# A change to a kernel

A Trainium2 kernel in Tile. Each change is traced through the code before it is run; then its result is given, and at the end why.

## The inputs

From the reference program:

~~~python
kernel_name = 'mk_cond_resid_d4_seqx_r4_9d0153'
~~~

The reference program's inputs, by name, type and shape:

~~~text
x: float32 [32, 64, 1024]
itok_B_78_3631: int32 [32]
itok_B_0_15: int32 [32]
itok_B_1_14: int32 [32]
itok_B_2_6: int32 [32]
L0_cond_log_dt: float32 [64]
L0_cond_C: float32 [64, 64, 2]
L0_cond_log_A_real: float32 [64, 64]
L0_cond_A_imag: float32 [64, 64]
L0_cond_D: float32 [64]
L1_cond_weight: float32 [16, 1024, 1024]
L2_cond_weight: float32 [16, 1024, 1024]
L3_cond_W_gate: float32 [2752, 1024]
L3_cond_W_up: float32 [2752, 1024]
L3_cond_W_down: float32 [1024, 2752]
L3_cond_A_gate: float32 [1, 16, 16, 1024]
L3_cond_B_gate: float32 [1, 16, 2752, 16]
L3_cond_A_up: float32 [1, 16, 16, 1024]
L3_cond_B_up: float32 [1, 16, 2752, 16]
L3_cond_A_down: float32 [1, 16, 16, 2752]
L3_cond_B_down: float32 [1, 16, 1024, 16]
~~~

## The kernel

This version passes the check below. Parts that the changes do not touch are left out, as marked.

~~~python
import math
from contextlib import ExitStack
import concourse.bass as bass
import concourse.tile as tile
from concourse import mybir
from concourse._compat import with_exitstack
F32 = mybir.dt.float32
F32R = mybir.dt.float32r
I32 = mybir.dt.int32
AF = mybir.ActivationFunctionType
ALU = mybir.AluOpType
SP = mybir.EngineType.SP
P = 128
B, H, L = 32, 64, 1024
NS = 64
KT = L // P
F = 2752
FT = F // P
TAIL = F - FT * P
R = 16
NE = 16
GB = 4
GT = GB * H
NG = B // GB
CHUNKS = (4, 8, 8, 8, 4)
TMAX = max(CHUNKS) * H
BLOCKS = (5, 4, 4, 4, 4)
NB = len(BLOCKS)
BMAX = max(BLOCKS)
FIRST = tuple(sum(BLOCKS[:k]) for k in range(NB))
ADW = BMAX * P
NQ = FT // 2 + 1
HG = 8
LQ = 32
KROW = P + L
TWO_PI = 2.0 * math.pi
MAGIC = 1.5 * 2.0**23
# ... lines 38 to 40 left out
LN2_HI = 0.693359375
LN2_LO = math.log(2.0) - LN2_HI
PI_IN = 3.1415925
CO_LVAL = 0
CO_PHI = CO_LVAL + 2 * LQ
CO_SGN = CO_PHI + 4
CO_POS = CO_SGN + 1
CO_GU = CO_POS + KT
CO_AD = CO_GU + 1
CO_BD = CO_AD + 1
CO_Q = CO_BD + 2
CO_K = CO_Q + NQ
CO_ID = CO_K + NB
CO_BM = CO_ID + P
CO_N = CO_BM + GT
@with_exitstack
def kernel_body(
    ctx: ExitStack,
    tc: tile.TileContext,
    consts: bass.AP,
    xt: bass.AP,
    xf: bass.AP,
    ssm: bass.AP,
    lens: bass.AP,
    ids: bass.AP,
    ids_lora: bass.AP,
# ... lines 67 to 76 left out
):
    nc = tc.nc
    starts = [sum(CHUNKS[:c]) for c in range(len(CHUNKS))]
    n_chunks = len(CHUNKS)
    cpool = ctx.enter_context(tc.tile_pool(name="cpool", bufs=1))
    xpool = ctx.enter_context(tc.tile_pool(name="xpool", bufs=2))
    wpool = ctx.enter_context(tc.tile_pool(name="wpool", bufs=W_BUFS))
    apool = ctx.enter_context(tc.tile_pool(name="apool", bufs=2))
    psum = ctx.enter_context(
        tc.tile_pool(name="psum", bufs=6, space=bass.MemoryType.PSUM)
    )
    psumy = ctx.enter_context(
        tc.tile_pool(name="psumy", bufs=1, space=bass.MemoryType.PSUM)
    )
    dram = ctx.enter_context(
        tc.tile_pool(name="dram", bufs=1, space=bass.MemoryType.DRAM)
    )
    def ps_tile(name):
        return psum.tile([P, 512], F32, tag="ps", name=name)
    cst = cpool.tile([P, CO_N], F32, tag="cst", name="cst")
    nc.sync.dma_start(cst, consts)
    ident = cst[:, CO_ID : CO_ID + P]
    bmask = cst[:, CO_BM : CO_BM + GT]
    def col(i):
        return cst[:, i : i + 1]
    ids_sb = cpool.tile([1, 2 * B], I32, tag="ids", name="ids_sb")
    nc.sync.dma_start(ids_sb, ids)
    il = cpool.tile([P, NG + n_chunks], I32, tag="il", name="il")
    nc.sync.dma_start(il, ids_lora)
    rows_gu = cpool.tile([P, NG], I32, tag="rgu", name="rows_gu")
    rows_bgu = cpool.tile([P, NG, NQ], I32, tag="rbgu", name="rows_bgu")
    rows_bd = cpool.tile([P, NG], I32, tag="rbd", name="rows_bd")
    rows_ad = cpool.tile([P, n_chunks, NB], I32, tag="rad", name="rows_ad")
    def lora_rows():
        gf = cpool.tile([P, NG], F32, tag="gf", name="gf")
        nc.vector.tensor_scalar(gf, il[:, :NG], float(R), col(CO_GU), ALU.mult, ALU.add)
        nc.vector.tensor_copy(rows_gu, gf)
        for g in range(NG):
            nc.vector.tensor_scalar(
                rows_bgu[:, g, :], cst[:, CO_Q : CO_Q + NQ], gf[:, g : g + 1], None, ALU.add
            )
        nc.vector.tensor_scalar(
            rows_bd, il[:, :NG], col(CO_BD), col(CO_BD + 1), ALU.mult, ALU.add
        )
        cf = cpool.tile([P, n_chunks], F32, tag="cf", name="cf")
        nc.vector.tensor_scalar(cf, il[:, NG:], float(R), col(CO_AD), ALU.mult, ALU.add)
        for c in range(n_chunks):
            nc.vector.tensor_scalar(
                rows_ad[:, c, :], cst[:, CO_K : CO_K + NB], cf[:, c : c + 1], None, ALU.add
            )
    xs = {}
    def x_tile(c):
        xs[c] = xpool.tile([P, KT, CHUNKS[c] * H], F32, tag="x", name=f"x{c}")
        return xs[c]
    def split(src, n, name):
        hi = wpool.tile([P, L], F32R, tag="hi", name=f"hi_{name}")
        lo = wpool.tile([P, L], F32R, tag="lo", name=f"lo_{name}")
        nc.scalar.copy(hi[:, :n], src)
        nc.vector.tensor_tensor(lo[:, :n], src, hi[:, :n], ALU.subtract)
        return hi, lo
    def load(src, n, name):
        raw = wpool.tile([P, L], F32, tag="raw", name=f"raw_{name}", bufs=RAW_BUFS)
        dst = raw[:, :n]
        if len(src.shape) == 3:
            dst = dst.rearrange("p (a b) -> p a b", a=src.shape[1])
        return raw, nc.sync.dma_start(dst, src)
    loads = []
    def adapter(w, layer, b):
        c = max(i for i in range(n_chunks) if starts[i] <= b)
        lo_col = (b - starts[c]) * H
        name = f"a{layer}_{b}"
        st = {}
        def begin():
            with ExitStack() as after:
                if len(loads) > 3:
                    after.enter_context(tc.issue_after(loads[-4]))
                st["e"] = nc.values_load(
                    ids_sb[0:1, layer * B + b : layer * B + b + 1],
                    engines=[SP],
                    min_val=0,
                    max_val=NE - 1,
                )
            cols = xs[c][:, :, lo_col : lo_col + H]
            hl = apool.tile([P, KT, 2, H], F32R, tag="hl", name=f"hl_{name}")
            nc.scalar.copy(hl[:, :, 0, :], cols)
            nc.vector.tensor_tensor(hl[:, :, 1, :], cols, hl[:, :, 0, :], ALU.subtract)
            st["hl"] = hl
            st["y"] = psumy.tile([P, L], F32, tag="y", name=f"y_{name}")
        def step(kt):
            if kt == 0:
                begin()
            raw, ld = load(
                w[bass.ds(st["e"], 1), :, kt * L : (kt + 1) * L].rearrange("e p f -> p (e f)"),
                L,
                f"{name}_{kt}",
            )
            if kt == KT - 1:
                loads.append(ld.ins)
            for part, wt in enumerate(split(raw, L, f"{name}_{kt}")):
                for o in range(2):
                    nc.tensor.matmul(
                        st["y"][:, o * 512 : (o + 1) * 512],
                        st["hl"][:, kt, :, :].rearrange("p s t -> p (s t)"),
                        wt[:, o * 512 : (o + 1) * 512],
                        start=(kt == 0 and part == 0),
                        stop=(kt == KT - 1 and part == 1),
                    )
            if kt == KT - 1:
                st["ysb"] = []
                for o in range(2):
                    ysb = apool.tile([P, 512], F32, tag="ysb", name=f"ysb_{name}_{o}", bufs=YSB_BUFS)
                    nc.scalar.copy(ysb, st["y"][:, o * 512 : (o + 1) * 512])
                    st["ysb"].append(ysb)
        def end():
            for o in range(2):
                ps = ps_tile(f"py_{name}_{o}")
                for i in range(4):
                    nc.tensor.transpose(
                        ps[:, i * P : (i + 1) * P],
                        st["ysb"][o][:, i * P : (i + 1) * P],
                        ident,
                    )
                pv = ps.rearrange("p (k s t) -> p k s t", k=4, s=2)
                cols = xs[c][:, 4 * o : 4 * o + 4, lo_col : lo_col + H]
                nc.vector.tensor_tensor(cols, pv[:, :, 0, :], cols, ALU.add)
                nc.vector.tensor_tensor(cols, pv[:, :, 1, :], cols, ALU.add)
        return [lambda kt=kt: step(kt) for kt in range(KT)], end
    def adapters(c):
        n = CHUNKS[c]
        order = []
        for i in range(n + 1):
            if i < n:
                order.append((w1, 0, starts[c] + i))
            if i > 0:
                order.append((w2, 1, starts[c] + i - 1))
        ready = None
        for w, layer, b in order:
            steps, end = adapter(w, layer, b)
            for i, s in enumerate(steps):
                s()
                if i == 1 and ready is not None:
                    ready()
                    ready = None
                yield
            if layer == 1 and b == starts[c] + n - 1:
                end()
            else:
                ready = end
    def ffn_pools():
        return ctx.enter_context(tc.tile_pool(name="fpool", bufs=1))
    def gather(table, index, width, tag, name, bufs):
        t = fpool.tile([P, width], F32, tag=tag, name=name, bufs=bufs)
        nc.gpsimd.indirect_dma_start(
            out=t,
            out_offset=None,
            in_=table,
            in_offset=bass.IndirectOffsetOnAxis(ap=index, axis=0),
        )
        return t
    def ffn(c):
        T = CHUNKS[c] * H
        G = T // GT
        g0 = starts[c] // GB
        x_c = xs[c]
        fhi = fpool.tile([P, KT, TMAX], F32R, tag="fhi", name=f"fhi_{c}")
        flo = fpool.tile([P, KT, TMAX], F32R, tag="flo", name=f"flo_{c}")
        for b in range(CHUNKS[c]):
            cols = slice(b * H, (b + 1) * H)
            nc.scalar.copy(fhi[:, :, cols], x_c[:, :, cols])
            nc.vector.tensor_tensor(
                flo[:, :, cols], x_c[:, :, cols], fhi[:, :, cols], ALU.subtract
            )
        def gcols(g):
            return slice(g * GT, (g + 1) * GT)
        lora = []
        for g in range(G):
            name = f"{c}_{g}"
            raw = gather(agu, rows_gu[:, g0 + g : g0 + g + 1], L, "gr", f"agu_{name}", 3)
            ahi = wpool.tile([P, L], F32R, tag="hi", name=f"aguh_{name}")
            alo = wpool.tile([P, L], F32R, tag="lo", name=f"agul_{name}")
            for q in range(0, KT, 4):
                ps = ps_tile(f"pa_{name}_{q}")
                for i in range(4):
                    nc.tensor.transpose(
# ... lines 261 to 277 left out
            tm = fpool.tile([P, GT], F32, tag="tm", name=f"tm_{name}")
            thi = fpool.tile([P, GT], F32R, tag=f"thi{g}", name=f"thi_{name}")
            tlo = fpool.tile([P, GT], F32R, tag=f"tlo{g}", name=f"tlo_{name}")
            tg = fpool.tile([P, GT], F32R, tag=f"tg{g}", name=f"tg_{name}")
            tu = fpool.tile([P, GT], F32R, tag=f"tu{g}", name=f"tu_{name}")
# ... lines 283 to 291 left out
        def bgu_piece(q):
            pieces = []
            for g in range(G):
# ... lines 295 to 298 left out
                sg = fpool.tile([P, 2 * P], F32R, tag=f"sg{g}", name=f"sg_{name}")
                su = fpool.tile([P, 2 * P], F32R, tag=f"su{g}", name=f"su_{name}")
# ... lines 301 to 305 left out
            return pieces
        def project(ps, hi, lo, n=P):
            for kt in range(KT):
                s = slice(kt * P, kt * P + n)
                for i, (wt, xx) in enumerate(((hi, fhi), (hi, flo), (lo, fhi))):
                    nc.tensor.matmul(
                        ps[:, :T],
                        wt[:, s],
                        xx[:, kt, :T],
                        start=(kt == 0 and i == 0),
                        stop=False,
                    )
        def lora_up(ps, g, pairs):
            for i, (wt, tt_) in enumerate(pairs):
                nc.tensor.matmul(
                    ps[:, gcols(g)], wt, tt_, start=False, stop=(g == G - 1 and i == len(pairs) - 1)
                )
        def down_rows(k):
            nj = BLOCKS[k] + (k == NB - 1)
            raw = gather(ad, rows_ad[:, c, k : k + 1], ADW, "gr", f"ad_{c}_{k}", 3)
            t = fpool.tile([P, BMAX, 2, 2, 64], F32R, tag="ads", name=f"ads_{c}_{k}")
# ... lines 327 to 345 left out
        acc = fpool.tile([P, TMAX], F32, tag="acc", name=f"acc_{c}")
        bts = bgu_piece(0)
        for k in range(NB):
            act = [
                fpool.tile([P, BMAX, TMAX], F32R, tag=f"act{i}", name=f"act{i}_{c}_{k}")
# ... lines 351 to 353 left out
            def gated(gate, up, n, ahi, alo, name):
                sg = fpool.tile([P, TMAX], F32, tag="sg", name=f"sgm_{name}", bufs=2)
                nc.scalar.activation(sg[:n, :T], gate, AF.Sigmoid)
                nc.vector.tensor_tensor(sg[:n, :T], sg[:n, :T], gate, ALU.mult)
                nc.vector.tensor_tensor(sg[:n, :T], sg[:n, :T], up, ALU.mult)
                nc.scalar.copy(ahi, sg[:n, :T])
                nc.vector.tensor_tensor(alo, sg[:n, :T], ahi, ALU.subtract)
# ... lines 361 to 391 left out
            if k == NB - 1:
# ... lines 393 to 397 left out
                for g in range(G):
                    thi, tlo, _, _ = lora[g]
                    sg, su = bts[g]
                    bh = fpool.tile([P, P], F32R, tag=f"bh{g}", name=f"bh_{c}_{g}")
                    bl = fpool.tile([P, P], F32R, tag=f"bl{g}", name=f"bl_{c}_{g}")
# ... lines 403 to 410 left out
                up = fpool.tile([P, TMAX], F32, tag="sg", name=f"upt_{c}", bufs=2)
# ... lines 412 to 440 left out
            if k == NB - 1:
                td = fpool.tile([P, TMAX], F32, tag="sg", name=f"td_{c}", bufs=2)
# ... lines 443 to 457 left out
            for ht in range(KT):
# ... lines 459 to 477 left out
                if k == NB - 1:
                    for g in range(G):
                        bh = fpool.tile(
                            [P, P], F32R, tag=f"bdh{g}", name=f"bdh_{c}_{ht}_{g}", bufs=2
                        )
                        bl = fpool.tile(
                            [P, P], F32R, tag=f"bdl{g}", name=f"bdl_{c}_{ht}_{g}", bufs=2
                        )
                        src = bdr[g][:, ht * P : (ht + 1) * P]
                        nc.scalar.copy(bh, src)
                        nc.vector.tensor_tensor(bl, src, bh, ALU.subtract)
                        lora_up(
                            ps,
# ... lines 491 to 495 left out
                        )
                nc.vector.tensor_tensor(x_c[:, ht, :], ps[:, :T], x_c[:, ht, :], ALU.add)
                if k == NB - 1:
                    nc.scalar.dma_start(
                        out[:, ht, starts[c] * H : starts[c] * H + T], x_c[:, ht, :]
                    )
                yield
    n_steps = 1 + 2 * FT + 1 + NB * KT
    spilled = convolution(tc, cst, xt, xf, ssm, lens, x_tile, ps_tile, dram, lora_rows, starts)
    for _ in adapters(0):
        pass
    fpool = ffn_pools()
    for c in range(n_chunks):
        other = iter(())
        n_other = 0
        if c + 1 < n_chunks:
            if c + 1 in spilled:
                nc.sync.dma_start(x_tile(c + 1), spilled[c + 1])
            other = adapters(c + 1)
            n_other = CHUNKS[c + 1] * 2 * KT
        done = 0
        for i, _ in enumerate(ffn(c)):
            want = min(n_other, (i + 1) * n_other // (n_steps - 2))
            while done < want:
                next(other)
                done += 1
        for _ in other:
            pass
RAW_BUFS = 6
W_BUFS = 5
YSB_BUFS = 2
def convolution(tc, cst, xt, xf, ssm, lens, x_tile, ps_tile, dram, lora_rows, starts):
    nc = tc.nc
    with ExitStack() as ctx:
        s1 = ctx.enter_context(tc.tile_pool(name="s1", bufs=1))
        s2 = ctx.enter_context(tc.tile_pool(name="s2", bufs=2))
        par = s1.tile([P, 6, H], F32, tag="par", name="par")
        nc.sync.dma_start(par, ssm)
        ln = s1.tile([P, B], I32, tag="len", name="ln")
        nc.sync.dma_start(ln, lens.partition_broadcast(P))
        aim, cre, cim, dskip = (par[:, i, :] for i in range(2, 6))
        n_small = [0]
        def small():
            n_small[0] += 1
            return s1.tile([P, H], F32, tag=f"sm{n_small[0]}", name=f"sm{n_small[0]}")
        def col(i):
            return cst[:, i : i + 1]
        def tt(o, a, b, op):
            nc.vector.tensor_tensor(o, a, b, op)
            return o
        def sine(theta, phi, turns, new):
            k, r = new("k"), new("r")
            nc.vector.tensor_scalar(k, theta, 1.0 / TWO_PI, turns, ALU.mult, ALU.add)
            nc.vector.tensor_scalar(k, k, MAGIC, MAGIC, ALU.add, ALU.subtract)
            nc.vector.scalar_tensor_tensor(r, k, -C1, theta, ALU.mult, ALU.add)
            nc.vector.scalar_tensor_tensor(r, k, -C2, r, ALU.mult, ALU.add)
            nc.vector.scalar_tensor_tensor(r, k, -C3, r, ALU.mult, ALU.add)
            nc.vector.tensor_scalar(r, r, phi, PI_IN, ALU.add, ALU.min)
            nc.vector.tensor_scalar(r, r, -PI_IN, None, ALU.max)
            s = new("s")
            nc.scalar.activation(s, r, AF.Sin)
            return s
        def exponential(v):
            n = v.shape[1]
            def new(name, dtype=F32):
                return s1.tile([P, n], dtype, tag=f"ex{name}", name=f"ex{name}")
            k, r, q, e = new("k"), new("r"), new("q"), new("e", I32)
            nc.vector.tensor_scalar(k, v, 1.0 / math.log(2.0), MAGIC, ALU.mult, ALU.add)
            nc.vector.tensor_scalar(k, k, MAGIC, -126.0, ALU.subtract, ALU.max)
            nc.vector.tensor_scalar(k, k, 127.0, None, ALU.min)
            nc.vector.scalar_tensor_tensor(r, k, -LN2_HI, v, ALU.mult, ALU.add)
            nc.vector.scalar_tensor_tensor(r, k, -LN2_LO, r, ALU.mult, ALU.add)
            nc.vector.tensor_scalar(q, r, 1.0 / math.factorial(8), None, ALU.mult)
            for i in range(7, 0, -1):
                nc.vector.scalar_tensor_tensor(
                    q, q, 1.0 / math.factorial(i), r, ALU.add, ALU.mult
                )
            nc.vector.tensor_scalar(e, k, 127.0, None, ALU.add)
            nc.vector.tensor_scalar(e, e, 23, None, ALU.logical_shift_left)
            nc.vector.scalar_tensor_tensor(
                k, q, 1.0, e.bitcast(F32), ALU.add, ALU.mult
            )
            return k
        x, y = small(), small()
        ex = exponential(par[:, 0:2, :].rearrange("p i h -> p (i h)"))
        dt, ea = ex[:, :H], ex[:, H:]
        nc.vector.scalar_tensor_tensor(x, ea, -1.0, dt, ALU.mult, ALU.mult)
        tt(y, aim, dt, ALU.mult)
        t, em, ep = small(), small(), small()
        nc.scalar.activation(t, x, AF.Tanh, scale=0.5)
        nc.vector.tensor_scalar(em, t, -1.0, 1.0, ALU.mult, ALU.add)
        nc.vector.reciprocal(em, em)
        nc.vector.scalar_tensor_tensor(em, t, 2.0, em, ALU.mult, ALU.mult)
        nc.vector.tensor_scalar(ep, em, 1.0, None, ALU.add)
        yh = small()
        nc.vector.tensor_scalar(yh, y, 0.5, None, ALU.mult)
        sh = sine(yh, 0.0, 0.0, lambda _: small())
        ch = sine(yh, math.pi / 2, 0.25, lambda _: small())
        zr, zi, u = small(), small(), small()
        nc.vector.scalar_tensor_tensor(u, ep, 2.0, sh, ALU.mult, ALU.mult)
        tt(zi, u, ch, ALU.mult)
        tt(u, u, sh, ALU.mult)
        tt(zr, em, u, ALU.subtract)
        nr, ni, v = small(), small(), small()
        tt(nr, zr, cre, ALU.mult)
        tt(v, zi, cim, ALU.mult)
        tt(nr, nr, v, ALU.subtract)
        tt(ni, zr, cim, ALU.mult)
        tt(v, zi, cre, ALU.mult)
        tt(ni, ni, v, ALU.add)
        den, w, ctr, cti = small(), small(), small(), small()
        tt(den, ea, ea, ALU.mult)
        tt(w, aim, aim, ALU.mult)
        tt(den, den, w, ALU.add)
        nc.vector.reciprocal(den, den)
        nc.vector.tensor_scalar(den, den, col(CO_SGN), None, ALU.mult)
        tt(ctr, ni, aim, ALU.mult)
        tt(w, nr, ea, ALU.mult)
        tt(ctr, ctr, w, ALU.subtract)
        tt(ctr, ctr, den, ALU.mult)
        tt(cti, ni, ea, ALU.mult)
        tt(w, nr, aim, ALU.mult)
        nc.vector.scalar_tensor_tensor(cti, cti, -1.0, w, ALU.mult, ALU.subtract)
        tt(cti, cti, den, ALU.mult)
        lnf = s1.tile([P, B], F32, tag="lnf", name="lnf")
        nc.vector.tensor_copy(lnf, ln)
        mask = s1.tile([P, KT, B], F32, tag="mask", name="mask")
        for kt in range(KT):
            nc.vector.tensor_scalar(
                mask[:, kt, :], lnf, col(CO_POS + kt), None, ALU.is_gt
            )
        maskf = mask.rearrange("p k b -> p (k b)")
        zero = s1.tile([HG, P], F32, tag="zero", name="zero")
        nc.vector.memset(zero, 0.0)
        xs = []
        for c, n in enumerate(CHUNKS):
            if c < 2:
                xs.append(x_tile(c))
            else:
                xs.append(s1.tile([P, KT, n * H], F32, tag=f"xc{c}", name=f"xc{c}"))
            nc.scalar.dma_start(xs[c], xt[:, :, starts[c] * H : (starts[c] + n) * H])
        def kernels(g):
            h0 = g * HG
            shape = [P, HG, LQ]
            def over_l(ap):
                return ap[:, h0 : h0 + HG].unsqueeze(2).to_broadcast(shape)
            def over_h(at):
                return cst[:, at : at + LQ].unsqueeze(1).to_broadcast(shape)
            n = [0]
            def big(tag):
                n[0] += 1
                return s1.tile(shape, F32, tag=f"b{tag}", name=f"b{tag}{g}_{n[0]}")
            def powers(at, tag):
                theta, rho = big(f"th{tag}"), big(f"rho{tag}")
                tt(theta, over_l(y), over_h(at), ALU.mult)
                tt(rho, over_l(x), over_h(at), ALU.mult)
                nc.scalar.activation(rho, rho, AF.Exp)
                return theta, rho
            th1, rho1 = powers(CO_LVAL, "1")
            th2, rho2 = powers(CO_LVAL + LQ, "2")
            def flat_sine(theta, i, tag):
                return sine(
                    theta.rearrange("p h l -> p (h l)"),
                    col(CO_PHI + i),
                    col(CO_PHI + 2 + i),
                    lambda q: big(q if q == "k" else f"{q}{tag}").rearrange("p h l -> p (h l)"),
                ).rearrange("p (h l) -> p h l", l=LQ)
            p1 = flat_sine(th1, 0, "p")
            q1 = flat_sine(th1, 1, "q")
            p2 = flat_sine(th2, 0, "e")
            gt = s2.tile(shape, F32, tag="gt", name=f"gt{g}")
            et = s2.tile(shape, F32, tag="et", name=f"et{g}")
            tt(et, p2, rho2, ALU.mult)
            tt(p1, p1, over_l(ctr), ALU.mult)
            tt(q1, q1, over_l(cti), ALU.mult)
            tt(p1, p1, q1, ALU.add)
            tt(gt, p1, rho1, ALU.mult)
            ps = ps_tile(f"pk{g}")
            for i in range(HG):
                nc.tensor.matmul(
                    ps[:LQ, i * LQ : (i + 1) * LQ],
                    gt[:, i, :],
                    et[:, i, :],
                    start=True,
                    stop=True,
                )
            ks = s2.tile([LQ, HG, LQ], F32, tag="ks", name=f"ks{g}")
            nc.vector.tensor_copy(ks.rearrange("a h b -> a (h b)"), ps[:LQ, : HG * LQ])
            k0 = ks[0:1, :, 0]
            tt(k0, k0, dskip[0:1, h0 : h0 + HG], ALU.add)
            kp = dram.tile([HG, KROW], F32, tag=f"kp{g}", name=f"kp{g}")
            nc.scalar.dma_start(kp[:, :P], zero)
            nc.scalar.dma_start(kp[:, P:].rearrange("h (a b) -> a h b", b=LQ), ks)
            return kp
        def convolve(g, kp):
            for h0 in range(0, HG, 4):
                ha = g * HG + h0
                uf = s2.tile([P, 4, KT, B], F32, tag="uf", name=f"uf{ha}")
                nc.sync.dma_start(uf, xf[:, ha : ha + 4])
                tmp = s2.tile([P, 4, KT * B], F32, tag="tmp", name=f"tmp{ha}", bufs=1)
                for i in range(0, 4, 2):
                    hk = s2.tile([P, 2, L], F32, tag="hk", name=f"hk{ha + i}")
                    nc.sync.dma_start(
                        hk,
                        bass.AP(
                            tensor=kp.tensor,
                            offset=kp[h0 + i : h0 + i + 1, 1:2].offset,
                            ap=[[1, P], [KROW, 2], [1, L]],
                        ),
                    )
                    ps = ps_tile(f"pc{ha + i}").rearrange("p (i t) -> p i t", i=2)
                    for j in range(2):
                        for d in range(KT):
                            nc.tensor.matmul(
                                ps[:, j, d * B :],
                                hk[:, j, d * P : (d + 1) * P],
                                uf[:, i + j, : KT - d, :].rearrange("p k b -> p (k b)"),
                                start=(d == 0),
                                stop=(d == KT - 1),
                            )
                    tt(
                        tmp[:, i : i + 2, :],
                        ps,
                        maskf.unsqueeze(1).to_broadcast([P, 2, KT * B]),
                        ALU.mult,
                    )
                tv = tmp.rearrange("p i (k b) -> p k b i", b=B)
                for c, n in enumerate(CHUNKS):
                    xv = xs[c].rearrange("p k (b h) -> p k b h", h=H)[:, :, :, ha : ha + 4]
                    bs = slice(starts[c], starts[c] + n)
                    tt(xv, xv, tv[:, :, bs, :], ALU.add)
        ready = kernels(0)
        for g in range(H // HG):
            nxt = kernels(g + 1) if g + 1 < H // HG else None
            convolve(g, ready)
            ready = nxt
        lora_rows()
        spilled = {}
        for c in range(2, len(CHUNKS)):
            t = dram.tile([P, KT, CHUNKS[c] * H], F32, tag=f"xd{c}", name=f"xd{c}")
            nc.scalar.dma_start(t, xs[c])
            spilled[c] = t
        return spilled
def _constants(np):
    p = np.arange(P)
    im = p >= NS
    c = np.zeros((P, CO_N), np.float32)
    c[:, CO_LVAL : CO_LVAL + LQ] = LQ * np.arange(LQ)
    c[:, CO_LVAL + LQ : CO_LVAL + 2 * LQ] = np.arange(LQ)
    for i, turns in enumerate((np.where(im, 0.0, 0.25), np.where(im, 0.25, 0.5))):
        c[:, CO_PHI + i] = TWO_PI * turns
        c[:, CO_PHI + 2 + i] = turns
    c[:, CO_SGN] = np.where(im, -2.0, 2.0)
    c[:, CO_POS : CO_POS + KT] = p[:, None] + P * np.arange(KT)
    c[:, CO_GU] = NE * R * (p // 64) + p % R
    c[:, CO_AD] = p % R
    c[:, CO_BD] = np.where(p < 64, 0, R)
    c[:, CO_BD + 1] = np.where(p < 64, NE * R + p, p % R)
    c[:, CO_Q : CO_Q + NQ] = 2 * NE * R * np.arange(NQ)
    c[:, CO_K : CO_K + NB] = NE * R * np.arange(NB)
    c[:, CO_ID : CO_ID + P] = np.eye(P)
    c[:, CO_BM : CO_BM + GT] = 0.5 * (p[:, None] % 64 // R == np.arange(GT) // H)
    return c
def _layouts(np, v):
    cont = np.ascontiguousarray
    def pad(a, axis, size):
        width = [(0, 0)] * a.ndim
        width[axis] = (0, size - a.shape[axis])
        return np.pad(a, width)
    x = v["x"].reshape(B, H, KT, P)
    xt = x.transpose(3, 2, 0, 1).reshape(P, KT, B * H)
    xf = x[..., ::-1].transpose(3, 1, 2, 0)
    def states(a):
        return np.concatenate([a.T, a.T])
    c = v["L0_cond_C"]
    ssm = np.stack(
        [
            np.broadcast_to(v["L0_cond_log_dt"], (P, H)),
            states(v["L0_cond_log_A_real"]),
            states(v["L0_cond_A_imag"]),
            states(c[..., 0]),
# ... lines 777 to 780 left out
    )
    def adapters(w):
        return w.transpose(0, 2, 1).reshape(NE, KT, P, L).transpose(0, 2, 1, 3).reshape(NE, P, KT * L)
    def hidden(w):
        n = w.shape[0] // P
        return w.reshape(n, P, KT, P).transpose(0, 3, 2, 1).reshape(n, P, L)
# ... lines 787 to 796 left out
    def b_rows(b):
        b = pad(b[0].transpose(0, 2, 1).reshape(NE * R, F), 1, NQ * 2 * P)
        return b.reshape(NE * R, NQ, 2 * P).transpose(1, 0, 2)
# ... lines 800 to 805 left out
    columns = [np.tile(np.repeat(lora[g * GB : (g + 1) * GB], R), 2) for g in range(NG)]
    at = 0
    for n in CHUNKS:
        columns.append(np.tile(np.repeat(lora[at : at + n], R), 8 // n))
# ... lines 810 to 829 left out
def kernel(**inputs):
# ... lines 831 to 835 left out
    args = [
        nc.dram_tensor(
# ... lines 838 to 841 left out
    out = nc.dram_tensor("out_y", (P, KT, B * H), F32, kind="ExternalOutput").ap()
# ... lines 843 to 851 left out
~~~

## The check

Each version is built for the chip and then run in the instruction-level simulator with its race detector on. The run must end, and the outputs must be finite and agree with the reference within bounds. A version can fail by a data race, a semaphore race, a deadlock, NaN or inf, wrong values, a read of memory that it has not written, or a refusal by the build. The simulator fills memory that was never written with NaN and refuses most reads of bytes that still belong to an earlier tile. Tile gives a tile its slot at its first write; tiles of one tag take their slots in the order in which the code first writes them, while other ready work may be reordered; a deadlock over slots is found when the kernel is built.

## Change 1, to the kernel above

~~~diff
--- before.py
+++ after.py
@@ -30,7 +30,6 @@
 FIRST = tuple(sum(BLOCKS[:k]) for k in range(NB))
 ADW = BMAX * P
 NQ = FT // 2 + 1
-HG = 8
 LQ = 32
 KROW = P + L
 TWO_PI = 2.0 * math.pi
@@ -93,8 +92,12 @@
     )
     def ps_tile(name):
         return psum.tile([P, 512], F32, tag="ps", name=name)
+    ahead = ExitStack()
+    before = ahead.enter_context(tc.tile_pool(name="before", bufs=1))
+    par = before.tile([P, 6, H], F32, tag="par", name="par")
+    nc.sync.dma_start(par, ssm)
     cst = cpool.tile([P, CO_N], F32, tag="cst", name="cst")
-    nc.sync.dma_start(cst, consts)
+    nc.scalar.dma_start(cst, consts)
     ident = cst[:, CO_ID : CO_ID + P]
     bmask = cst[:, CO_BM : CO_BM + GT]
     def col(i):
@@ -103,6 +106,8 @@
     nc.sync.dma_start(ids_sb, ids)
     il = cpool.tile([P, NG + n_chunks], I32, tag="il", name="il")
     nc.sync.dma_start(il, ids_lora)
+    ln = before.tile([P, B], I32, tag="len", name="ln")
+    nc.sync.dma_start(ln, lens.partition_broadcast(P))
     rows_gu = cpool.tile([P, NG], I32, tag="rgu", name="rows_gu")
     rows_bgu = cpool.tile([P, NG, NQ], I32, tag="rbgu", name="rows_bgu")
     rows_bd = cpool.tile([P, NG], I32, tag="rbd", name="rows_bd")
@@ -128,17 +133,29 @@
     def x_tile(c):
         xs[c] = xpool.tile([P, KT, CHUNKS[c] * H], F32, tag="x", name=f"x{c}")
         return xs[c]
+    early = {}
     def split(src, n, name):
-        hi = wpool.tile([P, L], F32R, tag="hi", name=f"hi_{name}")
-        lo = wpool.tile([P, L], F32R, tag="lo", name=f"lo_{name}")
+        first = early.get("pool")
+        if first is not None:
+            hi = first.tile([P, L], F32R, tag=f"hi_{name}", name=f"hi_{name}")
+            lo = first.tile([P, L], F32R, tag=f"lo_{name}", name=f"lo_{name}")
+        else:
+            hi = wpool.tile([P, L], F32R, tag="hi", name=f"hi_{name}")
+            lo = wpool.tile([P, L], F32R, tag="lo", name=f"lo_{name}")
         nc.scalar.copy(hi[:, :n], src)
-        nc.vector.tensor_tensor(lo[:, :n], src, hi[:, :n], ALU.subtract)
+        with ExitStack() as after:
+            if early.get("after") is not None:
+                after.enter_context(tc.issue_after(early["after"]))
+            nc.vector.tensor_tensor(lo[:, :n], src, hi[:, :n], ALU.subtract)
         return hi, lo
     def load(src, n, name):
         raw = wpool.tile([P, L], F32, tag="raw", name=f"raw_{name}", bufs=RAW_BUFS)
         dst = raw[:, :n]
         if len(src.shape) == 3:
             dst = dst.rearrange("p (a b) -> p a b", a=src.shape[1])
+        elif len(src.shape) == 5:
+            _, a, b, c, d = src.shape
+            dst = dst.rearrange("p (a b c d) -> p a b c d", a=a, b=b, c=c, d=d)
         return raw, nc.sync.dma_start(dst, src)
     loads = []
     def adapter(w, layer, b):
@@ -222,6 +239,19 @@
                 end()
             else:
                 ready = end
+    def late_x(c):
+        n = CHUNKS[c]
+        x = x_tile(c)
+        nc.sync.dma_start(x, xt[:, :, starts[c] * H : (starts[c] + n) * H])
+        xv = x.rearrange("p k (b h) -> p b k h", h=H)
+        b0 = starts[c] - starts[2]
+        for q in range(0, H // 4, 4):
+            raw, _ = load(late[:, q : q + 4, b0 : b0 + n], 4 * n * KT * 4, f"y{c}_{q}")
+            rv = raw[:, : 4 * n * KT * 4].rearrange("p (g b k i) -> p g b k i", g=4, b=n, k=KT)
+            for g in range(4):
+                h = (q + g) * 4
+                cols = xv[:, :, :, h : h + 4]
+                nc.vector.tensor_tensor(cols, rv[:, g], cols, ALU.add)
     def ffn_pools():
         return ctx.enter_context(tc.tile_pool(name="fpool", bufs=1))
     def gather(table, index, width, tag, name, bufs):
@@ -501,16 +531,26 @@
                     )
                 yield
     n_steps = 1 + 2 * FT + 1 + NB * KT
-    spilled = convolution(tc, cst, xt, xf, ssm, lens, x_tile, ps_tile, dram, lora_rows, starts)
-    for _ in adapters(0):
-        pass
+    with ahead:
+        early["pool"] = before
+        late, last = convolution(
+            tc, cst, par, ln, xt, xf, x_tile, ps_tile, dram, starts
+        )
+        with tc.issue_after(last):
+            lora_rows()
+        early["after"] = last
+        for i, _ in enumerate(adapters(0)):
+            if i == N_EARLY - 1:
+                early["pool"] = None
+            elif i == N_EARLY + W_BUFS:
+                early["after"] = None
     fpool = ffn_pools()
     for c in range(n_chunks):
         other = iter(())
         n_other = 0
         if c + 1 < n_chunks:
-            if c + 1 in spilled:
-                nc.sync.dma_start(x_tile(c + 1), spilled[c + 1])
+            if c > 0:
+                late_x(c + 1)
             other = adapters(c + 1)
             n_other = CHUNKS[c + 1] * 2 * KT
         done = 0
@@ -524,16 +564,25 @@
 RAW_BUFS = 6
 W_BUFS = 5
 YSB_BUFS = 2
-def convolution(tc, cst, xt, xf, ssm, lens, x_tile, ps_tile, dram, lora_rows, starts):
+N_EARLY = 3
+GROUPS = (4, 8, 12, 12, 12, 16)
+HG = max(GROUPS)
+HK_BUFS = 3
+def convolution(tc, cst, par, ln, xt, xf, x_tile, ps_tile, dram, starts):
     nc = tc.nc
     with ExitStack() as ctx:
         s1 = ctx.enter_context(tc.tile_pool(name="s1", bufs=1))
         s2 = ctx.enter_context(tc.tile_pool(name="s2", bufs=2))
-        par = s1.tile([P, 6, H], F32, tag="par", name="par")
-        nc.sync.dma_start(par, ssm)
-        ln = s1.tile([P, B], I32, tag="len", name="ln")
-        nc.sync.dma_start(ln, lens.partition_broadcast(P))
         aim, cre, cim, dskip = (par[:, i, :] for i in range(2, 6))
+        n_groups = len(GROUPS)
+        firsts = [sum(GROUPS[:g]) for g in range(n_groups)]
+        made = {}
+        zero = s1.tile([HG, P], F32, tag="zero", name="zero")
+        nc.vector.memset(zero, 0.0)
+        kps = []
+        for g, n in enumerate(GROUPS):
+            kps.append(dram.tile([n, KROW], F32, tag=f"kp{g}", name=f"kp{g}"))
+            nc.scalar.dma_start(kps[g][:, :P], zero[:n])
         n_small = [0]
         def small():
             n_small[0] += 1
@@ -552,9 +601,8 @@
             nc.vector.scalar_tensor_tensor(r, k, -C3, r, ALU.mult, ALU.add)
             nc.vector.tensor_scalar(r, r, phi, PI_IN, ALU.add, ALU.min)
             nc.vector.tensor_scalar(r, r, -PI_IN, None, ALU.max)
-            s = new("s")
-            nc.scalar.activation(s, r, AF.Sin)
-            return s
+            nc.scalar.activation(r, r, AF.Sin)
+            return r
         def exponential(v):
             n = v.shape[1]
             def new(name, dtype=F32):
@@ -581,42 +629,44 @@
         dt, ea = ex[:, :H], ex[:, H:]
         nc.vector.scalar_tensor_tensor(x, ea, -1.0, dt, ALU.mult, ALU.mult)
         tt(y, aim, dt, ALU.mult)
-        t, em, ep = small(), small(), small()
-        nc.scalar.activation(t, x, AF.Tanh, scale=0.5)
-        nc.vector.tensor_scalar(em, t, -1.0, 1.0, ALU.mult, ALU.add)
-        nc.vector.reciprocal(em, em)
-        nc.vector.scalar_tensor_tensor(em, t, 2.0, em, ALU.mult, ALU.mult)
-        nc.vector.tensor_scalar(ep, em, 1.0, None, ALU.add)
-        yh = small()
-        nc.vector.tensor_scalar(yh, y, 0.5, None, ALU.mult)
-        sh = sine(yh, 0.0, 0.0, lambda _: small())
-        ch = sine(yh, math.pi / 2, 0.25, lambda _: small())
-        zr, zi, u = small(), small(), small()
-        nc.vector.scalar_tensor_tensor(u, ep, 2.0, sh, ALU.mult, ALU.mult)
-        tt(zi, u, ch, ALU.mult)
-        tt(u, u, sh, ALU.mult)
-        tt(zr, em, u, ALU.subtract)
-        nr, ni, v = small(), small(), small()
-        tt(nr, zr, cre, ALU.mult)
-        tt(v, zi, cim, ALU.mult)
-        tt(nr, nr, v, ALU.subtract)
-        tt(ni, zr, cim, ALU.mult)
-        tt(v, zi, cre, ALU.mult)
-        tt(ni, ni, v, ALU.add)
-        den, w, ctr, cti = small(), small(), small(), small()
-        tt(den, ea, ea, ALU.mult)
-        tt(w, aim, aim, ALU.mult)
-        tt(den, den, w, ALU.add)
-        nc.vector.reciprocal(den, den)
-        nc.vector.tensor_scalar(den, den, col(CO_SGN), None, ALU.mult)
-        tt(ctr, ni, aim, ALU.mult)
-        tt(w, nr, ea, ALU.mult)
-        tt(ctr, ctr, w, ALU.subtract)
-        tt(ctr, ctr, den, ALU.mult)
-        tt(cti, ni, ea, ALU.mult)
-        tt(w, nr, aim, ALU.mult)
-        nc.vector.scalar_tensor_tensor(cti, cti, -1.0, w, ALU.mult, ALU.subtract)
-        tt(cti, cti, den, ALU.mult)
+        ctr, cti = small(), small()
+        def states():
+            t, em, ep = small(), small(), small()
+            nc.scalar.activation(t, x, AF.Tanh, scale=0.5)
+            nc.vector.tensor_scalar(em, t, -1.0, 1.0, ALU.mult, ALU.add)
+            nc.vector.reciprocal(em, em)
+            nc.vector.scalar_tensor_tensor(em, t, 2.0, em, ALU.mult, ALU.mult)
+            nc.vector.tensor_scalar(ep, em, 1.0, None, ALU.add)
+            yh = small()
+            nc.vector.tensor_scalar(yh, y, 0.5, None, ALU.mult)
+            sh = sine(yh, 0.0, 0.0, lambda _: small())
+            ch = sine(yh, math.pi / 2, 0.25, lambda _: small())
+            zr, zi, u = small(), small(), small()
+            nc.vector.scalar_tensor_tensor(u, ep, 2.0, sh, ALU.mult, ALU.mult)
+            tt(zi, u, ch, ALU.mult)
+            tt(u, u, sh, ALU.mult)
+            tt(zr, em, u, ALU.subtract)
+            nr, ni, v = small(), small(), small()
+            tt(nr, zr, cre, ALU.mult)
+            tt(v, zi, cim, ALU.mult)
+            tt(nr, nr, v, ALU.subtract)
+            tt(ni, zr, cim, ALU.mult)
+            tt(v, zi, cre, ALU.mult)
+            tt(ni, ni, v, ALU.add)
+            den, w = small(), small()
+            tt(den, ea, ea, ALU.mult)
+            tt(w, aim, aim, ALU.mult)
+            tt(den, den, w, ALU.add)
+            nc.vector.reciprocal(den, den)
+            nc.vector.tensor_scalar(den, den, col(CO_SGN), None, ALU.mult)
+            tt(ctr, ni, aim, ALU.mult)
+            tt(w, nr, ea, ALU.mult)
+            tt(ctr, ctr, w, ALU.subtract)
+            tt(ctr, ctr, den, ALU.mult)
+            tt(cti, ni, ea, ALU.mult)
+            tt(w, nr, aim, ALU.mult)
+            nc.vector.scalar_tensor_tensor(cti, cti, -1.0, w, ALU.mult, ALU.subtract)
+            tt(cti, cti, den, ALU.mult)
         lnf = s1.tile([P, B], F32, tag="lnf", name="lnf")
         nc.vector.tensor_copy(lnf, ln)
         mask = s1.tile([P, KT, B], F32, tag="mask", name="mask")
@@ -624,54 +674,55 @@
             nc.vector.tensor_scalar(
                 mask[:, kt, :], lnf, col(CO_POS + kt), None, ALU.is_gt
             )
-        maskf = mask.rearrange("p k b -> p (k b)")
-        zero = s1.tile([HG, P], F32, tag="zero", name="zero")
-        nc.vector.memset(zero, 0.0)
+        n_here = starts[2]
+        n_late = B - n_here
         xs = []
-        for c, n in enumerate(CHUNKS):
-            if c < 2:
-                xs.append(x_tile(c))
-            else:
-                xs.append(s1.tile([P, KT, n * H], F32, tag=f"xc{c}", name=f"xc{c}"))
-            nc.scalar.dma_start(xs[c], xt[:, :, starts[c] * H : (starts[c] + n) * H])
+        for c in range(2):
+            xs.append(x_tile(c))
+            nc.scalar.dma_start(xs[c], xt[:, :, starts[c] * H : starts[c + 1] * H])
+        late = dram.tile([P, H // 4, n_late, KT, 4], F32, tag="late", name="late")
         def kernels(g):
-            h0 = g * HG
-            shape = [P, HG, LQ]
+            h0, n_h = firsts[g], GROUPS[g]
+            shape = [P, n_h, LQ]
             def over_l(ap):
-                return ap[:, h0 : h0 + HG].unsqueeze(2).to_broadcast(shape)
+                return ap[:, h0 : h0 + n_h].unsqueeze(2).to_broadcast(shape)
             def over_h(at):
                 return cst[:, at : at + LQ].unsqueeze(1).to_broadcast(shape)
             n = [0]
-            def big(tag):
+            def big(tag, pool=s1):
                 n[0] += 1
-                return s1.tile(shape, F32, tag=f"b{tag}", name=f"b{tag}{g}_{n[0]}")
-            def powers(at, tag):
-                theta, rho = big(f"th{tag}"), big(f"rho{tag}")
-                tt(theta, over_l(y), over_h(at), ALU.mult)
-                tt(rho, over_l(x), over_h(at), ALU.mult)
-                nc.scalar.activation(rho, rho, AF.Exp)
-                return theta, rho
-            th1, rho1 = powers(CO_LVAL, "1")
-            th2, rho2 = powers(CO_LVAL + LQ, "2")
+                t = pool.tile([P, HG, LQ], F32, tag=f"b{tag}", name=f"b{tag}{g}_{n[0]}")
+                return t[:, :n_h, :]
+            def product(a, at, tag):
+                t = big(tag)
+                tt(t, over_l(a), over_h(at), ALU.mult)
+                return t
+            rho1 = product(x, CO_LVAL, "rho1")
+            nc.scalar.activation(rho1, rho1, AF.Exp)
+            rho2 = product(x, CO_LVAL + LQ, "rho2")
+            nc.scalar.activation(rho2, rho2, AF.Exp)
+            yield
+            th1 = product(y, CO_LVAL, "th1")
+            th2 = product(y, CO_LVAL + LQ, "th2")
             def flat_sine(theta, i, tag):
                 return sine(
                     theta.rearrange("p h l -> p (h l)"),
                     col(CO_PHI + i),
                     col(CO_PHI + 2 + i),
-                    lambda q: big(q if q == "k" else f"{q}{tag}").rearrange("p h l -> p (h l)"),
+                    lambda q: big(q if q == "k" else f"r{tag}").rearrange("p h l -> p (h l)"),
                 ).rearrange("p (h l) -> p h l", l=LQ)
             p1 = flat_sine(th1, 0, "p")
             q1 = flat_sine(th1, 1, "q")
             p2 = flat_sine(th2, 0, "e")
-            gt = s2.tile(shape, F32, tag="gt", name=f"gt{g}")
-            et = s2.tile(shape, F32, tag="et", name=f"et{g}")
+            gt = big("gt")
+            et = big("et")
             tt(et, p2, rho2, ALU.mult)
             tt(p1, p1, over_l(ctr), ALU.mult)
             tt(q1, q1, over_l(cti), ALU.mult)
             tt(p1, p1, q1, ALU.add)
             tt(gt, p1, rho1, ALU.mult)
             ps = ps_tile(f"pk{g}")
-            for i in range(HG):
+            for i in range(n_h):
                 nc.tensor.matmul(
                     ps[:LQ, i * LQ : (i + 1) * LQ],
                     gt[:, i, :],
@@ -679,63 +730,70 @@
                     start=True,
                     stop=True,
                 )
-            ks = s2.tile([LQ, HG, LQ], F32, tag="ks", name=f"ks{g}")
-            nc.vector.tensor_copy(ks.rearrange("a h b -> a (h b)"), ps[:LQ, : HG * LQ])
+            ks = s1.tile([LQ, HG, LQ], F32, tag="ks", name=f"ks{g}")[:, :n_h, :]
+            made[g] = nc.vector.tensor_copy(
+                ks.rearrange("a h b -> a (h b)"), ps[:LQ, : n_h * LQ]
+            )
             k0 = ks[0:1, :, 0]
-            tt(k0, k0, dskip[0:1, h0 : h0 + HG], ALU.add)
-            kp = dram.tile([HG, KROW], F32, tag=f"kp{g}", name=f"kp{g}")
-            nc.scalar.dma_start(kp[:, :P], zero)
-            nc.scalar.dma_start(kp[:, P:].rearrange("h (a b) -> a h b", b=LQ), ks)
-            return kp
-        def convolve(g, kp):
-            for h0 in range(0, HG, 4):
-                ha = g * HG + h0
+            tt(k0, k0, dskip[0:1, h0 : h0 + n_h], ALU.add)
+            nc.scalar.dma_start(kps[g][:, P:].rearrange("h (a b) -> a h b", b=LQ), ks)
+        def convolve(g):
+            for h0 in range(0, GROUPS[g], 4):
+                ha = firsts[g] + h0
                 uf = s2.tile([P, 4, KT, B], F32, tag="uf", name=f"uf{ha}")
                 nc.sync.dma_start(uf, xf[:, ha : ha + 4])
-                tmp = s2.tile([P, 4, KT * B], F32, tag="tmp", name=f"tmp{ha}", bufs=1)
+                here = s2.tile([P, 4, KT, n_here], F32, tag="here", name=f"here{ha}")
+                there = s2.tile([P, n_late, KT, 4], F32, tag="there", name=f"there{ha}")
                 for i in range(0, 4, 2):
-                    hk = s2.tile([P, 2, L], F32, tag="hk", name=f"hk{ha + i}")
+                    hk = s2.tile([P, 2, L], F32, tag="hk", name=f"hk{ha + i}", bufs=HK_BUFS)
                     nc.sync.dma_start(
                         hk,
                         bass.AP(
-                            tensor=kp.tensor,
-                            offset=kp[h0 + i : h0 + i + 1, 1:2].offset,
+                            tensor=kps[g].tensor,
+                            offset=kps[g][h0 + i : h0 + i + 1, 1:2].offset,
                             ap=[[1, P], [KROW, 2], [1, L]],
                         ),
                     )
-                    ps = ps_tile(f"pc{ha + i}").rearrange("p (i t) -> p i t", i=2)
+                    ps = ps_tile(f"pc{ha + i}").rearrange("p (i k b) -> p i k b", i=2, b=B)
                     for j in range(2):
                         for d in range(KT):
                             nc.tensor.matmul(
-                                ps[:, j, d * B :],
+                                ps[:, j, d:, :].rearrange("p k b -> p (k b)"),
                                 hk[:, j, d * P : (d + 1) * P],
                                 uf[:, i + j, : KT - d, :].rearrange("p k b -> p (k b)"),
                                 start=(d == 0),
                                 stop=(d == KT - 1),
                             )
-                    tt(
-                        tmp[:, i : i + 2, :],
-                        ps,
-                        maskf.unsqueeze(1).to_broadcast([P, 2, KT * B]),
-                        ALU.mult,
-                    )
-                tv = tmp.rearrange("p i (k b) -> p k b i", b=B)
-                for c, n in enumerate(CHUNKS):
+                    for bs, dst in (
+                        (slice(0, n_here), here[:, i : i + 2]),
+                        (
+                            slice(n_here, B),
+                            there[:, :, :, i : i + 2].rearrange("p b k i -> p i k b"),
+                        ),
+                    ):
+                        n = bs.stop - bs.start
+                        tt(
+                            dst,
+                            ps[:, :, :, bs],
+                            mask[:, :, bs].unsqueeze(1).to_broadcast([P, 2, KT, n]),
+                            ALU.mult,
+                        )
+                nc.scalar.dma_start(late[:, ha // 4], there)
+                hv = here.rearrange("p i k b -> p k b i")
+                for c in range(2):
                     xv = xs[c].rearrange("p k (b h) -> p k b h", h=H)[:, :, :, ha : ha + 4]
-                    bs = slice(starts[c], starts[c] + n)
-                    tt(xv, xv, tv[:, :, bs, :], ALU.add)
-        ready = kernels(0)
-        for g in range(H // HG):
-            nxt = kernels(g + 1) if g + 1 < H // HG else None
-            convolve(g, ready)
-            ready = nxt
-        lora_rows()
-        spilled = {}
-        for c in range(2, len(CHUNKS)):
-            t = dram.tile([P, KT, CHUNKS[c] * H], F32, tag=f"xd{c}", name=f"xd{c}")
-            nc.scalar.dma_start(t, xs[c])
-            spilled[c] = t
-        return spilled
+                    tt(xv, xv, hv[:, :, starts[c] : starts[c + 1], :], ALU.add)
+        gens = [kernels(g) for g in range(n_groups)]
+        next(gens[0])
+        states()
+        for _ in gens[0]:
+            pass
+        for g in range(n_groups):
+            if g + 1 < n_groups:
+                for _ in gens[g + 1]:
+                    pass
+            convolve(g)
+        return late, made[n_groups - 1].ins
 def _constants(np):
     p = np.arange(P)
     im = p >= NS
~~~

### Trace

1. Hunks in order.
- `HG = 8` leaves the top; `HG = max(GROUPS)` = 16 returns lower.
- New pool `before` (bufs=1) holds `par`, `ln` and early hi/lo tiles; `consts` loads on the scalar queue.
- `split` may take tiles from `before` and puts the lo subtraction under `tc.issue_after`; `load` gains a 5-D case.
- `late_x(c)` fills x tiles 2 to 4 from `xt` plus DRAM `late`.
- The driver runs convolution and adapters(0) under `ahead`, with `lora_rows` behind `last`.
- Convolution: `kps` made first, sine in place, `states()`, six groups, generator `kernels`, `here`/`there` replacing `tmp`, `hk` bufs 3.

2. Names. Is `HG` bound before use? Its uses are inside `convolution`, which runs after the module has loaded. The call passes `tc, cst, par, ln, xt, xf, x_tile, ps_tile, dram, starts`, matching the signature. `late` is a closure name assigned before the first `late_x`. Any use inside a function in left-out lines would find the module-level name.

3. Space at the peak, in bytes per partition. Constants: CO_N = 64+4+1+8+1+1+2+11+5+128+256 = 481, so 1924, padded 1952. The rest of cpool is 256+64+32+352+32+128+32+32, total 2880. xpool 2*16384 = 32768. wpool (5+5+6)*4096 = 65536. apool 2*4096+2*2048 = 12288. Subtotal 113472.
`before`: 1536+128, plus early tiles. Steps 0, 1, 2 run before `i == N_EARLY - 1` clears the pool, so six tiles, 24576. Subtotal 139712.
s1: zero 512; smalls x,y,ctr,cti,t,em,ep,yh, two sines of two, zr,zi,u,nr,ni,v,den,w = 20*256 = 5120; ex 4*512 = 2048; lnf and mask 1152; ten big tags (rho1,rho2,th1,th2,k,rp,rq,re,gt,et) at 2048 = 20480; ks 2048. Total 31360.
s2: uf 8192, here 2*1536, there 2*2560, hk 3*8192 = 24576. Total 40960.
Grand total 212032. The Trainium skill's SBUF page leaves about 208 KiB after the descriptor scratch. It fits by about 800 bytes. The earlier version by the same sum stood at 211520, so growth is 512.

4. Do the early hi/lo tiles, created after s1 and s2 close, overlap those pools? They belong to `before`, which was opened earlier and is still open. The wpool tags `raw` and `hi` are in the same situation: opened before s1, first used after it. The sum above counts both as live together. `ahead` closes before `fpool` opens, so the stack order of pools holds, and the ffn phase has no extra bytes.

5. Groups: 4+8+12+12+12+16 = 64; firsts 0,4,12,24,36,48. Group 0: h0=0, one convolve trip, ha=0. Group 3: ha = 24, 28, 32. Group 5: ha = 48..60. All sixteen values of ha//4 are covered. In the last group, the kernel matmuls fill `ps[:LQ, :512]`, exactly one bank. Each matmul is its own start/stop group in disjoint columns, so clearing the bank's bits harms nothing complete.

6. Generator order. `next(gens[0])` runs the rho products and Exp, reading x, already computed. `states()` writes ctr and cti, and the remainder of gens[0] reads them. Later generators run in one pass before `convolve(g)`. Is `kps[g]` full before it is read? Columns 0..127 come from `zero[:n]`, columns 128..1151 from ks. The hk pattern begins at column 1 and reaches 1+127+1023 = 1151 = KROW-1. Both writers are ahead of the read in the trace, and tracking sits on the DRAM tile.

7. In-place sine: `nc.scalar.activation(r, r, AF.Sin)` reads and writes one elementwise range. p1 and q1 have tags brp and brq; th1 survives until q1 has read it. The shared bk is dead after the third reduction. Group g+1 reuses single slots after group g's readers, which is slot reuse that Tile orders. ks with one buffer waits for its DMA out, which depends on nothing later.

8. PSUM matmul view: `ps[:, j, d:, :]` flattened has (8-d)*32 columns, equal to `uf[:, i + j, : KT - d, :]`. d=0 spans 256 columns, d=7 writes the final 32. j=1 starts after j=0 has finished in program order, which the skill gives for matmuls.

9. Mask products. here takes [P,2,8,12]; there, viewed `p i k b`, takes [P,2,8,20] with steps 1, 4, 32. The mask broadcast matches, with three free dims each. PSUM supplies one input, SBUF the other, on the vector engine, which is legal. i=0 and i=2 fill all four columns of there before the DMA. `hv` slices are 0:4 and 4:12, within 12.

10. `late` is [P,16,20,8,4]; the write `late[:, ha // 4]` is [P,20,8,4]. Reading chunk 2: b0=0,n=8; chunk 3: b0=8,n=8; chunk 4: b0=16,n=4, ending at 20. Loads are 4*n*32 = 1024, 1024, 512 columns, within L. Source and target both have shape [P,4,n,8,4]; the last three source dims are contiguous, so three effective dims remain. h=(q+g)*4 matches ha. At q=12,g=3, h=60. cols and `rv[:, g]` are both [P,n,8,4]. Every byte has a writer.

11. Does every chunk's x get filled? Chunks 0 and 1 load in convolution. c=1,2,3 call `late_x(c + 1)`, giving 2, 3, 4; c=0 is skipped by `if c > 0`. The x tile for chunk 2 waits for x0, whose last reader is the output DMA in ffn(0), traced already. The raw tiles wait for slots of tag `raw`, which earlier loads hold until their splits or adds have read them; no cycle forms.

12. `issue_after(last)`. last is the group 5 tensor_copy on the vector engine; lora_rows and the early lo subtractions are vector instructions traced later. Could last need something behind them? It needs a ps slot, hence earlier pc tiles, hk loads and adds. None needs raw, hi or lo slots. Raw slots stay held until lo runs, so the seventh raw load must wait; if it sat on the sync queue ahead of an hk load, last would stall. Slots are given in the scheduler when free, and the freeing lo comes after last in that order, so the load is placed later. The first adapter matmul also needs hl from x0, finished only after convolve(5). The nested SP edge in `begin` concerns another engine. After i=8 the edge stops.

13. Moved loads: ssm to `par` on sync, `ln` after `il`, cst on scalar. All readers are tracked tiles whose waits are generated. zero has 16 rows and `zero[:n]` at most 16.

14. Weighing. No printed line gives a fault. The riskiest items are the margin of about 800 bytes, closed by the sum in step 3, and the new read of `late` through raw tiles, closed by `late[:, q : q + 4, b0 : b0 + n]` matching the sixteen writes. The lo ordering edge is the remaining deadlock risk, closed by slot order. The forecast is a pass.

Verdict before the run: it passes the check (chance of passing: 87 in 100).

### Result

The version passed the check.

## Why change 1 passed

A near version deadlocked:

~~~text
DeadlockException: Deadlock detected!
Tile uf8_504 (needed by I-505, InstDMACopy from kernel.py::749) is waiting for a slot of tag 'uf' of pool 's2' (bufs=2); all of that tag's slots are held by uf0_339, uf4_455.
Tile brho11_1_276 (needed by I-277, InstTensorTensor from kernel.py::597) is waiting for a slot of tag 'brho1' of pool 's1' (bufs=1); all of that tag's slots are held by brho10_1_154.
Tile brho21_2_279 (needed by I-280, InstTensorTensor from kernel.py::597) is waiting for a slot of tag 'brho2' of pool 's1' (bufs=1); all of that tag's slots are held by brho20_2_157.
[cut]
~~~

From that version to this one:

~~~diff
--- before.py
+++ after.py
@@ -139,5 +139,5 @@
         if first is not None:
             hi = first.tile([P, L], F32R, tag=f"hi_{name}", name=f"hi_{name}")
-            lo = src.bitcast(F32R)
+            lo = first.tile([P, L], F32R, tag=f"lo_{name}", name=f"lo_{name}")
         else:
             hi = wpool.tile([P, L], F32R, tag="hi", name=f"hi_{name}")
@@ -150,9 +150,5 @@
         return hi, lo
     def load(src, n, name):
-        first = early.get("pool")
-        if first is not None:
-            raw = first.tile([P, L], F32, tag=f"raw_{name}", name=f"raw_{name}")
-        else:
-            raw = wpool.tile([P, L], F32, tag="raw", name=f"raw_{name}", bufs=RAW_BUFS)
+        raw = wpool.tile([P, L], F32, tag="raw", name=f"raw_{name}", bufs=RAW_BUFS)
         dst = raw[:, :n]
         if len(src.shape) == 3:
@@ -606,7 +602,6 @@
             nc.vector.tensor_scalar(r, r, phi, PI_IN, ALU.add, ALU.min)
             nc.vector.tensor_scalar(r, r, -PI_IN, None, ALU.max)
-            s = new("s")
-            nc.scalar.activation(s, r, AF.Sin)
-            return s
+            nc.scalar.activation(r, r, AF.Sin)
+            return r
         def exponential(v):
             n = v.shape[1]
~~~

The new lambda `big(q if q == "k" else f"r{tag}")` gives every sine tile other than `k` the tag `br{tag}` in `s1`, which has bufs=1. This holds only because `sine` now ends with `nc.scalar.activation(r, r, AF.Sin)` and `return r`, so each call takes one tile of that tag.

The near version kept `s = new("s")` and `nc.scalar.activation(s, r, AF.Sin)`. In the first `flat_sine` call both tiles then want the one slot of `brp`. The write to `s` waits for `r` to be released, and that same activation is the last reader of `r`, so `kernels(0)` cannot finish.

The message's printed part shows the consequences. `brho10_1_154` and `brho20_2_157` stay held because the products with `rho1` and `rho2` come after the sines. `uf0_339` and `uf4_455` stay held because the convolutions wait for kernels that are never made. The `brp` line is likely in the cut part. The small sines are safe, since `small()` makes a new tag each time.

The rule comes from the code and the message: a tile needs a free slot of its tag at its first write. The other differences, the early `raw` tiles in `before` and `lo` as a bitcast of `src`, do not explain why group 0 never frees `rho1`. A run with only the sine lines changed is not shown.

On a chip. No chip run of this version is shown, and a pass in the simulator leaves that open.

The trace in hindsight. The forecast was right. Step 7 came nearest: it looked at the in-place Sin and the tags `brp` and `brq`, but tested only overlap and the reuse of slots between calls and between groups. It did not count how many live tiles one call asks of a bufs=1 tag, which is what keeps this version from deadlock. Step 14 therefore ranked the lo edge as the remaining deadlock risk and missed the sine slot.

Recounted, the peak is 212032 bytes against about 208 KiB, the earlier version by the same sum over the convolution's pools 211520, the `late` writes sixteen and the last `hk` column 1151.

The pass settles, for the build and simulator, the doubt on space in step 3 and on the slot order behind `issue_after(last)` in step 12, which rested partly on reasoning about the scheduler.

To carry over. When a change merges scratch tags or alters a tag-making lambda in a bufs=1 pool, count for each instruction whether its output tile and a still-live input tile ask for the same slot; if that instruction is the last reader of the input's old value and reads and writes one elementwise range, an in-place write is safe where a second tile of that tag deadlocks the build.
